# A change to a kernel

A Trainium2 kernel in raw Bass. Each change is traced through the code before it is run; then its result is given, and at the end why.

## The inputs

From the reference program:

~~~python
kernel_name = 'mk_sandwich_d1_jaxref_r4_cadaa4'
_drawn_inputs = setup_inputs
def setup_inputs(seed: int=0):
    np.random.seed(seed)
    _w = jnp.asarray
    def _L0_attn_setup():
        import math
        import jax, jax.numpy as jnp
        import numpy as np
        D_MODEL = 512
        NUM_HEADS = 16
        D_HEAD = D_MODEL // NUM_HEADS
        THETA = 10000.0
        def _rope_tables(seq_len, d_head):
            idx = jnp.arange(0, d_head, 2, dtype=jnp.float32)
            inv_freq = THETA ** (-idx / d_head)
            angles = jnp.arange(seq_len, dtype=jnp.float32)[:, None] * inv_freq[None, :]
            return (jnp.cos(angles), jnp.sin(angles))
        def _apply_rope(x, cos, sin):
            B, H, S, d = x.shape
            xp = x.reshape(B, H, S, d // 2, 2)
            xe, xo = (xp[..., 0], xp[..., 1])
            rot = jnp.stack([xe * cos - xo * sin, xe * sin + xo * cos], axis=-1)
            return rot.reshape(B, H, S, d)
        key = jax.random.key(seed)
        k_x, k_q, k_k, k_v, k_o = jax.random.split(key, 5)
        std = math.sqrt(2.0 / (D_MODEL + D_MODEL))
        x = jax.random.normal(k_x, (4, 512, D_MODEL), dtype=jnp.float32)
        Wq = jax.random.normal(k_q, (D_MODEL, D_MODEL), dtype=jnp.float32) * std
        Wk = jax.random.normal(k_k, (D_MODEL, D_MODEL), dtype=jnp.float32) * std
        Wv = jax.random.normal(k_v, (D_MODEL, D_MODEL), dtype=jnp.float32) * std
        Wo = jax.random.normal(k_o, (D_MODEL, D_MODEL), dtype=jnp.float32) * std
        return {'x': x, 'Wq': Wq, 'Wk': Wk, 'Wv': Wv, 'Wo': Wo}
    _L0_attn_in = _L0_attn_setup()
    def _L0_ffn_setup():
        import jax, jax.numpy as jnp
        import numpy as np
        E = 64
        K = 8
        D = 512
        F = 128
        FS = 128
        key = jax.random.key(seed)
        ks = jax.random.split(key, 9)
        s = 0.02
        return {'x': jax.random.normal(ks[0], (2, 256, D), jnp.float32), 'router_w': jax.random.normal(ks[1], (E, D), jnp.float32) * s, 'Wg': jax.random.normal(ks[2], (E, F, D), jnp.float32) * s, 'Wu': jax.random.normal(ks[3], (E, F, D), jnp.float32) * s, 'Wd': jax.random.normal(ks[4], (E, D, F), jnp.float32) * s, 'Wsg': jax.random.normal(ks[5], (FS, D), jnp.float32) * s, 'Wsu': jax.random.normal(ks[6], (FS, D), jnp.float32) * s, 'Wsd': jax.random.normal(ks[7], (D, FS), jnp.float32) * s, 'Wse': jax.random.normal(ks[8], (1, D), jnp.float32) * s}
    _L0_ffn_in = _L0_ffn_setup()
    _d = {'L0_attn_x': _L0_attn_in['x'], 'L0_attn_Wq': _L0_attn_in['Wq'], 'L0_attn_Wk': _L0_attn_in['Wk'], 'L0_attn_Wv': _L0_attn_in['Wv'], 'L0_attn_Wo': _L0_attn_in['Wo'], 'L0_ffn_router_w': _L0_ffn_in['router_w'], 'L0_ffn_Wg': _L0_ffn_in['Wg'], 'L0_ffn_Wu': _L0_ffn_in['Wu'], 'L0_ffn_Wd': _L0_ffn_in['Wd'], 'L0_ffn_Wsg': _L0_ffn_in['Wsg'], 'L0_ffn_Wsu': _L0_ffn_in['Wsu'], 'L0_ffn_Wsd': _L0_ffn_in['Wsd'], 'L0_ffn_Wse': _L0_ffn_in['Wse']}
    _x0 = _d['L0_attn_x']
    _d['L0_attn_x'] = jax.random.normal(jax.random.fold_in(jax.random.key(seed), 1), (4, 512, 512), dtype=_x0.dtype)
    del _x0
    return _d
def setup_inputs(seed=0):
    import zlib
    import numpy as np
    out = dict(_drawn_inputs(seed))
    spreads = {}
    factors = {}
    for name, (base, spread) in spreads.items():
        noise = np.random.default_rng([zlib.crc32(name.encode()), seed]).standard_normal(out[name].shape)
        drawn = base * np.exp(spread * noise) if base else spread * noise
        out[name] = jnp.asarray(drawn.astype(out[name].dtype))
    for name, factor in factors.items():
        out[name] = (out[name] * factor).astype(out[name].dtype)
    return out
~~~

## The kernel

This version passes the check below. Parts that the changes do not touch are left out, as marked.

~~~python
from contextlib import ExitStack
import numpy as np
import concourse.bass as bass
from concourse import mybir
FP32 = mybir.dt.float32
FP16 = mybir.dt.float16
INT32 = mybir.dt.int32
ACT = mybir.ActivationFunctionType
ALU = mybir.AluOpType
AX = mybir.AxisListType
P = 128
B, S, D = 4, 512, 512
H, DH = 16, 32
E, K, F = 64, 8, 128
THETA = 10000.0
EPS = 1e-5
TB = S // P
TILES = B * TB
DC = D // P
HG = P // DH
G = H // HG
QKV = 3 * P
GATEUP = 2 * F
MASKED = -1.0e38
SCALE = float(DH) ** -0.5
WCOLS = DC * GATEUP + D
NW = 8
XROW = D + E
HIGH = (B * S * K + E * (P - 1)) // P + 1
RING = 16
STEPPED = tuple(m for m in range(B * S // P * K) if m % 2 == 1)
DEEP = 6
TABLES = 3
COLS = HIGH + 2 * DEEP
LATE = 3
EARLY = TILES - LATE
HEAD = DEEP + 2
FILL_A = {3: 0, 4: 1, 5: 3, 6: 4, 7: 6, 8: 8, 9: 9, 10: 11, 11: 12, 12: 14}
HIDE_AFTER = {n: i - 1 for i, n in FILL_A.items()}
FILL_B = {4: 2, 6: 5, 7: 7, 9: 10, 11: 13, 12: 15}
BLOCKS = G * TB
ATT = B * BLOCKS
LEAD_PROJ = 4
LEAD_QKT = 2
ON_ACT = 3
FIRST_STEPS = [("xt", 0), ("xt", 1), ("proj", 0), ("xt", 2), ("proj", 1), ("xt", 3), ("proj", 2), ("qkt", 0),
               ("proj", 3), ("qkt", 1)]
NOWHERE = TABLES * B * S
SUM_ON_PE = tuple(i for i in range(TILES) if i not in (0, 3, 5, 8, 10, 13, 15))
ADD_AT = {i: (i - 3,) for i in range(3, TILES - 1)}
ADD_AT.update({TILES - 1: (TILES - 4, TILES - 3), TILES: (TILES - 2,), TILES + 1: (TILES - 1,)})
NORM_X_AT = (BLOCKS - 6, BLOCKS - 5, BLOCKS - 3, BLOCKS - 2)
def sandwich_kernel(nc, x, wqkv, wo, router, experts, rope, mask, ident, before, ones, upto, below,
                    steps, count, token, out):
    ctx = ExitStack()
    with ctx:
        def sb(name, shape, dtype=FP32):
            return ctx.enter_context(nc.sbuf_tensor(name, shape, dtype))
        def sem(name):
            return ctx.enter_context(nc.semaphore(name))
        x_sb = sb("x_sb", [P, TILES, D])
        attn_t = sb("attn_t", [P, TILES, G, P])
        x2_t = sb("x2_t", [P, DC, B * S])
        wo_sb = sb("wo_sb", [P, G, D])
        router_sb = sb("router_sb", [P, DC, E + 1])
        rope_sb = sb("rope_sb", [P, TB, 2 * DH])
        mask_sb = sb("mask_sb", [P, S])
        ident_sb = sb("ident_sb", [P, P])
        before_sb = sb("before_sb", [P, P])
        ones_sb = sb("ones_sb", [P, P])
        upto_sb = sb("upto_sb", [E, E])
        below_sb = sb("below_sb", [E, E])
        steps_sb = sb("steps_sb", [E, TB * B])
        count_sb = sb("count_sb", [P, HIGH + 1])
        count_h = sb("count_h", [P, HIGH], FP16)
        token_sb = sb("token_sb", [P, TILES])
        logits = sb("logits", [P, TILES, E + 1])
        stats = sb("stats", [P, TILES, 6])
        moments = sb("moments", [P, TILES, 2])
        rstd = sb("rstd", [P, TILES])
        small = sb("small", [P, 4, 8])
        top = sb("top", [P, TILES, K])
        rt = sb("rt", [P, 5, TILES])
        slot_i = sb("slot_i", [P, TILES, K], INT32)
        part_i = sb("part_i", [P, 2, TILES, K], INT32)
        low_1 = sb("low_1", [P, RING, P], FP16)
        n_col = sb("n_col", [E, 4])
        n_cmp = sb("n_cmp", [E, TILES])
        ends_i = sb("ends_i", [1, E], INT32)
        pairs_i = sb("pairs_i", [1, 2], INT32)
        weights_i = sb("weights_i", [1, COLS], INT32)
        ring_i = sb("ring_i", [1, COLS // DEEP, DEEP + 2], INT32)
        col_i = sb("col_i", [1, COLS], INT32)
        token_i = sb("token_i", [P, COLS], INT32)
        idx = sb("idx", [P, DEEP, 2], INT32)
        first_i = sb("first_i", [P, HEAD], INT32)
        big = sb("big", [P, NW * WCOLS])
        wqkv_sb = big[:, 0:DC * G * QKV].rearrange("p (c g n) -> p c g n", c=DC, g=G)
        x_t = big[:, 6144:8192].rearrange("p (c n) -> p c n", c=DC)
        qk_t = big[:, 8192:10240].rearrange("p (a o n) -> p a o n", a=2, o=2)
        w_ring = big[:, :].rearrange("p (r n) -> p r n", r=NW)
        work = sb("work", [P, 5120])
        probs = work[:, 0:2048].rearrange("p (a n) -> p a n", a=4)
        rden = work[:, 2048:2176].rearrange("p (h d) -> p h d", h=HG)
        rden_t = work[:, 2176:2304]
        roped = work[:, 3072:3584].rearrange("p (a n) -> p a n", a=2)
        rope_cos = work[:, 3584:3840]
        rope_sin = work[:, 3840:4096]
        xn = work[:, 4096:5120].rearrange("p (a n) -> p a n", a=2)
        delta = work[:, 2048:3072].rearrange("p (a n) -> p a n", a=2)
        rows_t = work[:, 1152:2176].rearrange("p (a c n) -> p a c n", a=2, c=DC)
        gate = work[:, 3200:3456].rearrange("p (a n) -> p a n", a=2)
        hidden = work[:, 3456:3712].rearrange("p (a n) -> p a n", a=2)
        hidden_t = work[:, 3712:3968].rearrange("p (a n) -> p a n", a=2)
        late_gate = work[:, 2432:2432 + LATE * F].rearrange("p (a n) -> p a n", a=LATE)
        late_hidden = work[:, 2816:2816 + LATE * F].rearrange("p (a n) -> p a n", a=LATE)
        late_turned = work[:, 768:768 + LATE * F].rearrange("p (a n) -> p a n", a=LATE)
        qkv_all = sb("qkv_all", [P, 2 * TB * QKV])
        qkv = qkv_all[:, :].rearrange("p (a t n) -> p a t n", a=2, t=TB)
        chosen = qkv_all[:, 0:1024].rearrange("p (t e) -> p t e", e=E)
        earlier = qkv_all[:, 1024:2048 + E].rearrange("p (t e) -> p t e", e=E)
        table_f = qkv_all[:, 0:HIGH]
        table_z = qkv_all[:, HIGH:2 * HIGH]
        high_1 = qkv_all[:, 1024:1024 + RING * (HIGH + 1) // 2].bitcast(FP16).rearrange("p (a n) -> p a n", a=RING)
        stepped_f = qkv_all[:, 384:384 + HIGH + 1]
        step_d = qkv_all[:, 640:640 + HIGH]
        step_at = work[:, 640:640 + TILES * K].rearrange("p (t k) -> p t k", k=K)
        slot_f = work[:, 0:P].rearrange("p (t k) -> p t k", k=K)
        part_f = work[:, P:3 * P].rearrange("p (a t k) -> p a t k", a=2, k=K)
        n_rep = qkv_all[0:E, 2496:2496 + P]
        past_end = qkv_all[0:E, 2624:2624 + HIGH]
        prob_e = wo_sb[:, 0:2, :].rearrange("p a n -> p (a n)").rearrange("p (t e) -> p t e", e=E)
        slots = wo_sb[:, 2:4, :].rearrange("p a n -> p (a n)").rearrange("p (t e) -> p t e", e=E)
        unchosen = work[:, 384:512].rearrange("p (a e) -> p a e", a=2)
        top_e = work[:, 512:512 + TILES * K].rearrange("p (t k) -> p t k", k=K)
        probs_t = x2_t[:, 0:2, :].rearrange("p c n -> p (c n)").rearrange("p (a h k n) -> p a h k n", a=2, h=HG, k=TB)
        zeros = x2_t[:, 2:4, :]
        x2_flat = x2_t[:, :, :].rearrange("p c n -> p (c n)")
        rows = [x2_t[:, q // 2, q % 2 * XROW:(q % 2 + 1) * XROW] for q in range(DEEP)]
        y_sb = [x2_t[:, DC - 1, q * D:(q + 1) * D] for q in range(DC - 1)] + \
            [x2_t[:, c, (DC - 1) * D:DC * D] for c in range(DEEP - DC + 1)]
        y_shared = attn_t[:, :, :, :].rearrange("p t g n -> p t (g n)")
# ... lines 143 to 147 left out
        def table_of(q):
            return (q + 1) % TABLES
        def sums_of(i):
            return sums[i // TB][:, i % TB, :, :]
        neg_max = sb("neg_max", [P, 4])
        den = sb("den", [P, 4])
        x2_rows = nc.dram_tensor("x2_rows", (B * S, XROW), FP32).ap()
        all_sums = nc.dram_tensor("sum_rows", (TABLES * B * S, D), FP32).ap()
        sum_rows = [all_sums[p * B * S:(p + 1) * B * S, :] for p in range(TABLES)]
        all_sums_v = all_sums.rearrange("(s t p) d -> p t s d", s=TABLES, p=P)
        ps = ctx.enter_context(nc.psum_tensor("ps", [P, 8, 512], FP32))
# ... lines 159 to 166 left out
        NIN = 14
# ... lines 168 to 172 left out
        s_eps = sem("s_eps")
        s_ln = sem("s_ln")
        s_std = sem("s_std")
        s_rstd = sem("s_rstd")
# ... lines 177 to 244 left out
        s_xg_ps = sem("s_xg_ps")
        s_xg = sem("s_xg")
# ... lines 247 to 269 left out
        def y_bank(i):
            return ps[:, 7 if i == 0 else (6, 0, 1)[i % 3], :]
        def shared_y_bank(i):
            return ps[:, {TILES - 2: 6, TILES - 1: 7}.get(i, 5), :]
        def sum_bank(i):
            return ps[:, 4 + SUM_ON_PE.index(i) % 4, :]
        block = ctx.enter_context(nc.Block())
        x_v = x.rearrange("(t p) d -> p t d", p=P)
# ... lines 278 to 280 left out
        LOADS = [(ident_sb[:, :], ident), (rope_sb[:, :, :], rope),
# ... lines 282 to 286 left out
        def every_batch(body):
            for b in range(B):
                body(b, b == B - 1)
        @block.sync
        def _(sp):
            sp.dma_start(x_sb[:, 0, :], x_v[:, 0, :]).then_inc(s_x0[0], 16)
            sp.dma_start(ident_sb[:, :], ident).then_inc(s_in[I_IDENT], 16)
            sp.dma_start(x_sb[:, 1, :], x_v[:, 1, :]).then_inc(s_x0[1], 16)
            sp.dma_start(wqkv_sb[:, :, 0, :], wqkv[:, :, 0, :]).then_inc(s_in[I_WQKV0], 16)
            for t in range(2, TB):
                sp.dma_start(x_sb[:, t, :], x_v[:, t, :]).then_inc(s_x0[t], 16)
            sp.dma_start(*LOADS[I_ROPE]).then_inc(s_in[I_ROPE], 16)
            for b in range(1, B):
                sp.dma_start(x_sb[:, b * TB:(b + 1) * TB, :], x_v[:, b * TB:(b + 1) * TB, :]).then_inc(s_xin[b], 16)
            sp.dma_start(*LOADS[I_MASK]).then_inc(s_in[I_MASK], 16)
            sp.dma_start(wqkv_sb[:, :, 1, :], wqkv[:, :, 1, :]).then_inc(s_wqkv1, 16)
            sp.dma_start(wqkv_sb[:, :, 2:G, :], wqkv[:, :, 2:G, :]).then_inc(s_in[I_WQKV], 16)
            for i in range(I_WO, len(LOADS)):
                sp.dma_start(*LOADS[i]).then_inc(s_in[i], 16)
            sp.wait_ge(s_attn, ATT)
            for r in range(NW - 1):
                sp.dma_start(w_ring[:, r, :], experts[r]).then_inc(s_wl[r], 16)
            sp.dma_start(w_ring[:, NW - 1, :], experts[E]).then_inc(s_ws, 16)
            for i in range(TILES):
                sp.wait_ge(s_x2, i + 1)
                sp.dma_start(x2_v[:, i, 0:D], xn[:, i % 2, :]).then_inc(s_x2d[i % 2], 16)
            sp.wait_ge(s_comb, TILES)
            with nc.allow_non_contiguous_dma(reason="64 weights beside each row"):
                sp.dma_start(x2_v[:, :, D:XROW], prob_e).then_inc(s_combd, 16)
            for r in range(NW - 1):
                sp.wait_ge(s_wl[r], 16)
                sp.sem_inc(s_ready, 1)
            def keep_shared(lo, hi):
                sp.wait_ge(s_sy, hi)
                sp.dma_start(sums_v[0][:, lo:hi, :], y_shared[:, lo:hi, :]).then_inc(s_ysh, 16)
            sp.wait_ge(s_scatter[0], 32)
            keep_shared(0, 6)
            keep_shared(6, EARLY)
            sp.wait_ge(s_sdn, TILES)
            sp.dma_start(w_ring[:, NW - 1, :], experts[NW - 1]).then_inc(s_wl[NW - 1], 16)
            keep_shared(EARLY, TILES)
            sp.wait_ge(s_wl[NW - 1], 16)
            sp.sem_inc(s_ready, 1)
            sp.wait_ge(s_tables, 4)
            with sp.Fori(0, E // NW - 1) as j:
                for r in range(NW):
                    end = sp.value_load(ends_i[0:1, bass.ts(j * NW + r, 1)], min_val=1, max_val=HIGH)
                    sp.wait_ge(s_dn, end)
                    sp.dma_start(w_ring[:, r, :], experts[j * NW + (r + NW)]).then_inc(s_wl[r], 16)
                    if r >= 2:
                        sp.wait_ge(s_wl[r - 2], (j + 2) * 16)
                        sp.sem_inc(s_ready, 1)
                for r in range(NW - 2, NW):
                    sp.wait_ge(s_wl[r], (j + 2) * 16)
                    sp.sem_inc(s_ready, 1)
            sp.wait_ge(s_routed, 1)
            for i in range(TILES):
                sp.dma_start(sums_of(i), all_sums_v[:, i, :, :]).then_inc(s_sums[i], 16)
            for i in range(TILES):
                sp.wait_ge(s_fin, i + 1)
                sp.dma_start(out_v[:, i, :], x_sb[:, i, :]).then_inc(s_out, 16)
            sp.wait_ge(s_out, 16 * TILES)
        @block.gpsimd
        def _(pool):
# ... lines 351 to 370 left out
                pool.wait_ge(s_rope, n + 1)
            pool.memset(zeros, 0.0).then_inc(s_zero, 1)
            pool.wait_ge(s_in[I_ROPE], 16)
            rope_tile(0, 0, 0)
            rope_tile(1, 0, 1)
            rope_tile(2, 0, 2)
            rope_tile(3, 0, 3)
            pool.wait_ge(s_zero, 1)
            pool.wait_ge(s_in[I_WQKV], 16)
            for p in range(TABLES):
                for half in range(2):
                    pool.dma_start(sums_v[p][:, 8 * half:8 * half + 8, :],
                                   zeros.rearrange("p c n -> p (c n)").rearrange("p (t n) -> p t n", n=D)).then_inc(s_scatter[p], 16)
            def batch(b, last):
                for i in range(BLOCKS - (LEAD_PROJ if last else 0)):
                    rope_tile(b * BLOCKS + (i + LEAD_PROJ), (i // TB + 1) % G, i % TB)
            every_batch(batch)
            for i in range(TILES + 4):
                if i < TILES:
                    pool.wait_ge(s_stat, i + 1)
                    pool.tensor_tensor(out=x_sb[:, i, :], in0=x_sb[:, i, :], in1=delta[:, i % 2, :],
                                       op=ALU.add).then_inc(s_x1, 1)
                if i == 0:
                    pool.memset(earlier[:, 0, :], 0.0).then_inc(s_first, 1)
                if i >= 4:
                    k = i - 4
                    pool.wait_ge(s_chosen, k + 1)
                    if k == 0:
                        pool.wait_ge(s_first, 1)
                    else:
                        pool.wait_ge(s_prefix, k)
                    pool.tensor_tensor(out=earlier[:, k + 1, :], in0=earlier[:, k, :], in1=chosen[:, k, :],
                                       op=ALU.add).then_inc(s_prefix, 1)
            def gather(q, at):
                pool.indirect_dma_start(rows[q], None, x2_rows,
                                        bass.IndirectOffsetOnAxis(ap=at, axis=0)).then_inc(s_gather[q], 16)
            def scatter(q):
                p = table_of(q)
                pool.indirect_dma_start(all_sums, bass.IndirectOffsetOnAxis(ap=idx[:, q, 1:2], axis=0), y_sb[q],
                                        None, bounds_check=last_sum, oob_is_err=False,
                                        compute_op=ALU.add).then_inc(s_scatter[p], 16)
            last_sum = pool.to_reg(TABLES * B * S - 1)
            for p in range(2):
                pool.wait_ge(s_x2d[p], 16 * (TILES // 2))
            pool.wait_ge(s_combd, 16)
            pool.wait_ge(s_tables, 4)
            full = pool.value_load(pairs_i[0:1, 0:1], min_val=(B * S * K // P + DEEP - 2) // DEEP - 1,
                                   max_val=(HIGH + DEEP - 2) // DEEP - 1)
            pool.wait_ge(s_sgu, EARLY)
            pool.wait_ge(s_head, 1)
            for t in range(DEEP + 1):
                if t >= DEEP:
                    pool.wait_ge(s_xg_ps, t - DEEP + 1)
                    pool.wait_ge(s_weight, t - DEEP + 1)
                gather(t % DEEP, first_i[:, t:t + 1])
            def pass_tile(j, c, gathers):
                t = j * DEEP + (c + 1)
                if gathers:
                    pool.wait_ge(s_idx, t)
                    pool.wait_ge(s_xg_ps, t + 1)
                    pool.wait_ge(s_weight, t + 1)
                    pool.sem_inc(s_issue, 1)
                    gather((c + 1) % DEEP, idx[:, (c + 1) % DEEP, 0:1])
                pool.wait_ge(s_y, t)
                pool.wait_ge(s_scatter[table_of(c)], (j * 2 + (c // TABLES + 2)) * 16)
                pool.sem_inc(s_issue, 1)
                scatter(c)
            with pool.Fori(0, full) as j:
                for c in range(DEEP):
                    pass_tile(j, c, True)
            for c in range(DEEP):
                pass_tile(full, c, c < 2)
            pool.wait_ge(s_y, full * DEEP + (DEEP + 1))
            pool.wait_ge(s_scatter[table_of(0)], (full * 2 + 4) * 16)
            pool.sem_inc(s_issue, 1)
            scatter(0)
            for q in range(DEEP):
                pool.wait_ge(s_gather[q], (full + (2 if q < 3 else 1)) * 16)
                pool.sem_inc(s_issue, 1)
            pool.wait_ge(s_xg_ps, full * DEEP + (DEEP + 3))
            pool.sem_inc(s_issue, 1)
            pool.wait_ge(s_weight, full * DEEP + (DEEP + 2))
            pool.sem_inc(s_issue, 1)
            for p in range(TABLES):
                pool.wait_ge(s_scatter[p], (full * 2 + (5 if p == table_of(0) else 4)) * 16)
                pool.sem_inc(s_issue, 1)
            pool.sem_inc(s_routed, 1)
        @block.scalar
        def _(act):
            eps = small[:, 0, 3:4]
            act.wait_ge(s_eps, 1)
            for t in range(TB):
                act.wait_ge(s_ln, t + 1)
                act.activation(rstd[:, t:t + 1], moments[:, t, 1:2], ACT.Sqrt, bias=eps).then_inc(s_std, 1)
            def evac_xt(b4, t, bank):
                act.wait_ge(s_xt_ps, b4 + t + 1)
                act.activation(x_t[:, :, bass.ts(t, P)], bank.rearrange("p (c n) -> p c n", c=DC),
                               ACT.Copy).then_inc(s_xt, 1)
            def evac_qkv(n, g, t, bank):
                act.wait_ge(s_qkv_ps, n + 1)
                act.activation(qkv[:, g % 2, t, :], bank[:, 0:QKV], ACT.Copy).then_inc(s_qkv, 1)
            for kind, t in FIRST_STEPS:
                if kind == "xt":
                    evac_xt(0, t, first_xt_bank[t])
                if kind == "proj":
                    evac_qkv(t, 0, t, first_qkv_bank[t])
            for b in range(1, B):
                act.wait_ge(s_ln, TB + b)
                act.activation(rstd[:, b * TB:(b + 1) * TB], moments[:, b * TB:(b + 1) * TB, 1], ACT.Sqrt, bias=eps).then_inc(s_std, 1)
            def exp(k, qt, h):
                n = (qt + 1) * P
                act.wait_ge(s_masked, k * HG + (h + 1))
                if k > 0:
                    act.wait_ge(s_turned, k * HG - (HG - 1 - h))
                    if h == 0:
                        act.wait_ge(s_rden, k)
                act.activation(probs[:, h, 0:n], s_bank[h][:, 0:n], ACT.Exp, bias=neg_max[:, h:h + 1],
                               scale=-1.0, accum_out=den[:, h:h + 1]).then_inc(s_exp, 1)
            def evac_pt(k, i, h):
                qt = i % TB
                act.wait_ge(s_turned, k * HG + (h + 1))
                act.activation(probs_t[:, i % 2, h, 0:qt + 1, :],
                               pt_bank[h % 2].rearrange("p (k n) -> p k n", k=TB)[:, 0:qt + 1, :],
                               ACT.Copy).then_inc(s_pt, 1)
            def evac_rden(k):
                act.wait_ge(s_rden_ps, k + 1)
                if k > 0:
                    act.wait_ge(s_attn, k)
                act.activation(rden_t, rden_bank, ACT.Copy).then_inc(s_rden_t, 1)
            for h in range(HG):
                exp(0, 0, h)
            def batch(b, last):
                for i in range(BLOCKS):
                    k = b * BLOCKS + i
                    evac_pt(k, i, 0)
                    evac_pt(k, i, 1)
                    if i >= BLOCKS - TB and not last:
                        evac_xt((b + 1) * TB, i % TB, qkv_bank)
                    evac_pt(k, i, 2)
                    evac_rden(k)
                    if i + 1 < BLOCKS or not last:
                        for h in range(HG):
                            exp(b * BLOCKS + (i + 1), (i + 1) % TB, h)
                    if i < BLOCKS - TB or not last:
                        evac_qkv(b * BLOCKS + (i + LEAD_PROJ), (i // TB + 1) % G, i % TB, qkv_bank)
            every_batch(batch)
            def write_row(r):
                act.wait_ge(s_nmr, r + 1)
                if r >= 2:
                    act.wait_ge(s_x2d[r % 2], 16 * (r // 2))
                    act.wait_ge(s_x2t_ps, r - 1)
                act.activation(xn[:, r % 2, :], x_sb[:, r, :], ACT.Identity, bias=small[:, r % 4, 7:8],
                               scale=small[:, r % 4, 6:7]).then_inc(s_x2, 1)
            for i in range(TILES + 3):
                if i < TILES:
                    act.wait_ge(s_var_y, i + 1)
                    act.activation(small[:, i % 4, 2:3], small[:, i % 4, 1:2], ACT.Sqrt, bias=eps).then_inc(s_std_y, 1)
                if 1 <= i <= TILES:
                    r = i - 1
                    act.wait_ge(s_var_x, r + 1)
                    act.activation(small[:, r % 4, 6:7], small[:, r % 4, 5:6], ACT.Sqrt, bias=eps).then_inc(s_std_x, 1)
                if i == 2:
                    for p in range(TABLES):
                        act.wait_ge(s_scatter[p], 32)
                if i == TILES:
                    write_row(i - 1)
                if 2 <= i < TILES + 2:
                    k = i - 2
                    act.wait_ge(s_x2t_ps, k + 1)
                    act.activation(x2_t[:, :, bass.ts(k, P)], ps[:, 2 + k % 2, :].rearrange("p (c n) -> p c n", c=DC),
                                   ACT.Copy).then_inc(s_x2t, 1)
                if i >= 3:
                    k = i - 3
                    act.wait_ge(s_log_ps, k + 1)
                    act.activation(logits[:, k, :], ps[:, 4 + k % 2, 0:E + 1], ACT.Copy).then_inc(s_log, 1)
                if 1 <= i < TILES:
                    write_row(i - 1)
            act.wait_ge(s_log, TILES)
            act.activation(rt[:, 4, :], logits[:, :, E], ACT.Exp, scale=-1.0).then_inc(s_e2, 1)
            act.wait_ge(s_neg, TILES)
            act.wait_ge(s_y_ps, TILES)
# ... lines 552 to 554 left out
            def steps_of(n):
                for m in range(n * K, (n + 1) * K):
                    if m in STEPPED:
                        if m >= RING:
                            act.wait_ge(s_one_used, m - RING + 1)
                        act.activation(high_1[:, m % RING, :], count_sb[:, :], ACT.Sign,
                                       bias=step_at[:, n, m % K:m % K + 1]).then_inc(s_step, 1)
# ... lines 562 to 571 left out
            def shared_hidden(k):
                act.wait_ge(s_sht, k + 1)
                if k < EARLY:
                    if k >= 2:
                        act.wait_ge(s_sdn, k - 1)
                    act.activation(hidden_t[:, k % 2, :], ps[:, 4, 0:P], ACT.Copy).then_inc(s_shte, 1)
                else:
                    act.activation(late_turned[:, k - EARLY, :], ps[:, 4, 0:P], ACT.Copy).then_inc(s_shte, 1)
            def shared_y(k):
                act.wait_ge(s_sdn, k + 1)
                if k == 0:
                    act.wait_ge(s_sigmoid, 1)
                act.activation(y_shared[:, k, :], shared_y_bank(k), ACT.Copy, scale=rt[:, 4, k:k + 1]).then_inc(s_sy, 1)
            def share_weights(lo, hi):
                act.wait_ge(s_e1, 1)
                act.wait_ge(s_share, 1)
                for i in range(lo, hi):
                    act.activation(prob_e[:, i, :], prob_e[:, i, :], ACT.Copy, scale=rt[:, 3, i:i + 1]).then_inc(s_comb, 1)
# ... lines 590 to 607 left out
            def turned(t, p):
                need = act.value_load(weights_i[0:1, bass.ts(t, 1)], min_val=1, max_val=E)
                act.wait_ge(s_ready, need)
                act.wait_ge(s_xg_ps, t + 1)
                act.activation(rows_t[:, p, :, :], ps[:, p, :].rearrange("p (c n) -> p c n", c=DC),
                               ACT.Copy).then_inc(s_xg, 1)
            def silu(t, p):
                act.wait_ge(s_gu, t + 1)
                act.activation(gate[:, p, :], ps[:, 2 + p, 0:F], ACT.Silu).then_inc(s_gate, 1)
# ... lines 617 to 632 left out
            with act.Fori(0, quads) as j:
                for c in range(DEEP):
                    t = j * DEEP + (c + 1)
                    turned(t + 2, (c + 1) % 2)
                    silu(t + 1, c % 2)
            act.preload_act_table(ACT.Sqrt)
            for i in range(TILES + 1):
                if i < TILES:
                    act.wait_ge(s_lnb, i + 1)
                    act.activation(rstd[:, i:i + 1], moments[:, i, 1:2], ACT.Sqrt, bias=small[:, 0, 3:4]).then_inc(s_lnf, 1)
                if i >= 1:
                    k = i - 1
                    act.wait_ge(s_lnd, k + 1)
                    total = sum_bank(k) if k in SUM_ON_PE else sums_of(k)[:, 0, :]
                    act.activation(sums_of(k)[:, 0, :], total, ACT.Identity, bias=moments[:, k, 0:1],
                                   scale=rstd[:, k:k + 1]).then_inc(s_norm, 1)
        @block.tensor
        def _(pe):
            def xt(b4, t, bank):
                pe.wait_ge(s_xn, b4 + t + 1)
                if b4 > 0:
                    pe.wait_ge(s_qkv, b4 * G + t)
                for c in range(DC):
                    mm = pe.transpose(bank[:, bass.ts(c, P)], xn[:, t % 2, bass.ts(c, P)], ident_sb[:, :])
                mm.then_inc(s_xt_ps, 1)
            def proj(n, g, t, bank, after_xt=None):
                if after_xt is not None:
                    pe.wait_ge(s_xt, after_xt + t + 1)
                else:
                    pe.wait_ge(s_qkv, n)
                for c in range(DC):
                    mm = pe.matmul(bank[:, 0:QKV], x_t[:, c, bass.ts(t, P)], wqkv_sb[:, c, g % G, :],
                                   start=(c == 0), stop=(c == DC - 1))
                mm.then_inc(s_qkv_ps, 1)
            def qkt(n, t, k):
                pe.wait_ge(s_rope, n + 1)
                if n < LEAD_QKT:
                    pe.wait_ge(s_qkv, TB - 1)
                if n > 0:
                    pe.wait_ge(s_qkt, n)
                if k is not None and k > 0:
                    pe.wait_ge(s_attn, k)
                for c in range(2):
                    mm = pe.transpose(turn_bank[:, bass.ts(c, P)], roped[:, t % 2, bass.ts(c, P)], ident_sb[:, :])
                mm.then_inc(s_qkt_ps, 1)
            def score(k, i):
# ... lines 679 to 686 left out
                for h in range(HG):
                    rows_h = slice(DH * h, DH * (h + 1))
                    mm = pe.matmul(s_bank[h][:, 0:n], qk_t[rows_h, g % 2, 0, bass.ts(qt, P)], qk_t[rows_h, g % 2, 1, 0:n],
                                   start=True, stop=True)
                mm.then_inc(s_scored, 1)
            pe.wait_ge(s_in[I_IDENT], 16)
# ... lines 693 to 703 left out
            def turn(k, i, h):
# ... lines 705 to 714 left out
                for c in range(qt + 1):
                    mm = pe.transpose(pt_bank[h % 2][:, bass.ts(c, P)], probs[:, h, bass.ts(c, P)], ident_sb[:, :])
                mm.then_inc(s_turned, 1)
            def turn_rden(k, qkts):
                pe.wait_ge(s_rden, k + 1)
                pe.wait_ge(s_qkt, qkts)
                if k > 0:
                    pe.wait_ge(s_attn, k)
                pe.transpose(rden_bank, rden[:, :, :].rearrange("p h d -> p (h d)"), ident_sb[:, :]).then_inc(s_rden_ps, 1)
            def weigh(k, i):
                g, qt = divmod(i, TB)
# ... lines 726 to 734 left out
            def project_part(i, g):
                if i == 0 and g == 0:
                    pe.wait_ge(s_qkv, ATT)
                    pe.wait_ge(s_in[I_WO], 16)
                mm = pe.matmul(y_bank(i), attn_t[:, i, g, :], wo_sb[:, g, :], start=(g == 0), stop=(g == G - 1))
                if g == G - 1:
                    mm.then_inc(s_y_ps, 1)
            def batch(b, last):
                for i in range(BLOCKS):
                    k = b * BLOCKS + i
                    turn(k, i, 0)
                    turn(k, i, 1)
                    if i + LEAD_QKT < BLOCKS or not last:
                        qkt(b * BLOCKS + (i + LEAD_QKT), (i + LEAD_QKT) % TB, k)
                    if i + 1 < BLOCKS or not last:
                        score(b * BLOCKS + (i + 1), (i + 1) % BLOCKS)
                    if i >= BLOCKS - TB and not last:
                        xt((b + 1) * TB, i % TB, qkv_bank)
                    if i == TB:
# ... lines 754 to 756 left out
                    turn_rden(k, b * BLOCKS + min(i + LEAD_QKT + 1, BLOCKS) if last else b * BLOCKS + (i + LEAD_QKT + 1))
                    if k > 0 and (i < BLOCKS - TB or not last):
                        proj(b * BLOCKS + (i + LEAD_PROJ), (i // TB + 1) % G, i % TB, qkv_bank,
                             after_xt=(b + 1) * TB if i >= BLOCKS - TB else None)
# ... lines 761 to 767 left out
            def project(i):
                if i >= 4:
                    pe.wait_ge(s_stat, i - 2)
                for g in range(G):
                    project_part(i, g)
            def turn_x2(i):
                pe.wait_ge(s_x2, i + 1)
                if i >= 2:
                    pe.wait_ge(s_x2t, i - 1)
                for c in range(DC):
                    mm = pe.transpose(ps[:, 2 + i % 2, bass.ts(c, P)], xn[:, i % 2, bass.ts(c, P)], ident_sb[:, :])
                mm.then_inc(s_x2t_ps, 1)
            def route(i):
                pe.wait_ge(s_x2t, i + 1)
                if i >= 2:
                    pe.wait_ge(s_log, i - 1)
                for c in range(DC):
                    mm = pe.matmul(ps[:, 4 + i % 2, 0:E + 1], x2_t[:, c, bass.ts(i, P)], router_sb[:, c, :],
                                   start=(c == 0), stop=(c == DC - 1))
                mm.then_inc(s_log_ps, 1)
# ... lines 788 to 803 left out
            def shared_turn(i):
                if i < EARLY:
                    pe.wait_ge(s_shid, i + 1)
                else:
                    pe.wait_ge(s_late, i - EARLY + 1)
                if i >= 1:
                    pe.wait_ge(s_shte, i)
                if i == 0:
                    pe.wait_ge(s_log, TILES)
                h = hidden[:, i % 2, :] if i < EARLY else late_hidden[:, i - EARLY, :]
                pe.transpose(ps[:, 4, 0:P], h, ident_sb[:, :]).then_inc(s_sht, 1)
            def shared_down(i):
                pe.wait_ge(s_shte, i + 1)
                if 1 <= i < TILES - 2:
                    pe.wait_ge(s_sy, i)
                h = hidden_t[:, i % 2, :] if i < EARLY else late_turned[:, i - EARLY, :]
                pe.matmul(shared_y_bank(i), h, w_ring[:, NW - 1, DC * GATEUP:WCOLS],
                          start=True, stop=True).then_inc(s_sdn, 1)
            tables = ps[:, 7, :]
            def rows_of_tile(half):
                pe.wait_ge(s_in[I_BEFORE], 16)
                pe.wait_ge(s_stat, TILES - 2 + half)
                pe.wait_ge(s_chosen, 8 * half + 8)
                mine = chosen[:, 8 * half:8 * half + 8, :].rearrange("p t e -> p (t e)")
                pe.matmul(ps[:, half, :], before_sb[:, :], mine, start=True, stop=False)
            def rows_ahead(half):
                pe.wait_ge(s_in[I_ONES], 16)
                pe.wait_ge(s_prefix, 8 * half + 8)
                ahead = earlier[:, 8 * half:8 * half + 8, :].rearrange("p t e -> p (t e)")
                pe.matmul(ps[:, half, :], ones_sb[:, :], ahead, start=False, stop=False)
            def count_rows():
                pe.wait_ge(s_in[I_ONES], 16)
                pe.wait_ge(s_prefix, TILES)
                pe.matmul(tables[0:E, 0:1], earlier[:, TILES, :], ones_sb[:, 0:1], start=True, stop=True).then_inc(s_cnt_ps, 1)
            def place_rows():
                for i in (I_UPTO, I_BELOW):
                    pe.wait_ge(s_in[i], 16)
                pe.wait_ge(s_cnt, 1)
                pe.matmul(tables[0:E, 8:9], upto_sb[:, :], n_col[:, 1:2], start=True, stop=True)
                pe.matmul(tables[0:1, 16:16 + E], n_col[:, 1:2], upto_sb[:, :], start=True, stop=True).then_inc(s_ends_ps, 1)
                for half in range(2):
                    below_8 = below_sb[:, :].rearrange("f (o e) -> f o e", o=1).broadcast_to([E, 8, E])
                    pe.matmul(ps[:, half, :], n_rep, below_8, start=False, stop=True).then_inc(s_slots_ps, 1)
            def tile_rows():
                pe.wait_ge(s_cnt, 2)
                pe.wait_ge(s_step_at, 1)
                pe.matmul(ps[0:1, 0, 0:HIGH], ones_sb[0:E, 0:1], past_end, start=True, stop=True).then_inc(s_row_ps, 1)
            def fill_table(n):
                for m in range(n * K, (n + 1) * K):
# ... lines 853 to 865 left out
                    project(i + 2)
                if i == TILES + 1:
                    turn_x2(i - 2)
                if i >= 3:
                    route(i - 3)
                if i == TILES:
                    rows_ahead(0)
                if 2 <= i <= TILES:
                    turn_x2(i - 2)
                if i == TILES - 1:
                    rows_of_tile(0)
            shared_up(0)
            count_rows()
            rows_of_tile(1)
            rows_ahead(1)
            place_rows()
            shared_up(1)
            slots_at = [pe.alloc_register(f"weights_slot{k}") for k in range(DEEP + 2)]
            def load_slots(j):
                pe.load(slots_at, ring_i[0:1, bass.ts(j, 1), :].rearrange("o j k -> o (j k)"))
            def slot_of(k):
                return pe.snap(slots_at[k], min_val=0, max_val=NW - 1)
            for i in range(1, EARLY):
                if i >= 2:
                    shared_up(i)
                shared_turn(i - 1)
                if i == 3:
                    tile_rows()
                if i in FILL_A:
                    fill_table(FILL_A[i])
                shared_down(i - 1)
                if i in FILL_B:
                    fill_table(FILL_B[i])
            def turn_rows(t, q, r):
                p = q % 2
                pe.wait_ge(s_gather[q], r)
                if not isinstance(t, int) or t >= 2:
                    pe.wait_ge(s_xg, t - 1)
                for c in range(DC):
                    mm = pe.transpose(ps[:, p, bass.ts(c, P)], rows[q][:, bass.ts(c, P)], ident_sb[:, :])
                mm.then_inc(s_xg_ps, 1)
            def up(t, p, slot):
                pe.wait_ge(s_xg, t + 1)
                for c in range(DC):
                    mm = pe.matmul(ps[:, 2 + p, 0:GATEUP], rows_t[:, p, c, :], w_ring[:, slot, c * GATEUP:(c + 1) * GATEUP],
                                   start=(c == 0), stop=(c == DC - 1))
                mm.then_inc(s_gu, 1)
            def turn_hidden(t, p):
                pe.wait_ge(s_hid, t + 1)
                pe.transpose(ps[:, 4, 0:P], hidden[:, p, :], ident_sb[:, :]).then_inc(s_ht_ps, 1)
            def down(t, p, slot):
                pe.wait_ge(s_ht, t + 1)
                pe.matmul(ps[:, 5 + p, :], hidden_t[:, p, :], w_ring[:, slot, DC * GATEUP:WCOLS],
                          start=True, stop=True).then_inc(s_dn, 1)
            pe.sem_inc(s_dn, 1)
            shared_up(13)
            shared_turn(12)
            shared_up(14)
            shared_down(12)
            pe.wait_ge(s_tables, 4)
            quads = pe.value_load(pairs_i[0:1, 1:2], min_val=(B * S * K // P + DEEP - 2) // DEEP,
                                  max_val=(HIGH + DEEP - 2) // DEEP)
            load_slots(0)
            turn_rows(0, 0, 16)
            shared_up(15)
            pe.wait_ge(s_late, 2)
            up(0, 0, slot_of(0))
            shared_turn(13)
            turn_rows(1, 1, 16)
            shared_down(13)
            shared_turn(14)
            pe.wait_ge(s_shte, TILES - 1)
            turn_hidden(0, 0)
            up(1, 1, slot_of(1))
            shared_down(14)
            pe.wait_ge(s_sy, TILES - 2)
            down(0, 0, slot_of(0))
            shared_turn(15)
            turn_rows(2, 2, 16)
            pe.wait_ge(s_late, LATE)
            shared_down(15)
            pe.wait_ge(s_sy, TILES - 1)
            with pe.Fori(0, quads) as j:
                for c in range(DEEP):
                    t = j * DEEP + (c + 1)
                    turn_rows(t + 2, (c + 3) % DEEP, (j + (1 + (c + 3) // DEEP)) * 16)
                    turn_hidden(t, (c + 1) % 2)
                    up(t + 1, c % 2, slot_of(c + 2))
                    down(t, (c + 1) % 2, slot_of(c + 1))
                load_slots(j + 1)
            for n, i in enumerate(SUM_ON_PE):
                pe.wait_ge(s_sums[i], 16)
                if n >= 4:
                    pe.wait_ge(s_norm, SUM_ON_PE[n - 4] + 1)
                for p in range(TABLES):
                    mm = pe.matmul(sum_bank(i), ident_sb[:, :], sums_of(i)[:, p, :], start=(p == 0), stop=(p == TABLES - 1))
                mm.then_inc(s_sum_ps, 1)
        @block.vector
        def _(dve):
            dve.memset(small[:, 0, 3:4], EPS).then_inc(s_eps, 1)
            def moments_of_tile(m):
                dve.bn_stats(stats[:, m, :], x_sb[:, m, :]).then_inc(s_moments, 1)
            def norm_x(b4, t):
                m = b4 + t
                if b4 > 0 or t >= 2:
                    dve.wait_ge(s_xt_ps, m - 1)
                dve.tensor_scalar(xn[:, t % 2, :], x_sb[:, m, :], moments[:, m, 0:1], rstd[:, bass.ts(m, 1)],
                                  ALU.subtract, ALU.mult).then_inc(s_xn, 1)
            def take_qkt(n, g, t):
                dve.wait_ge(s_qkt_ps, n + 1)
                dve.tensor_copy(qk_t[:, g % 2, :, bass.ts(t, P)],
                                turn_bank.rearrange("p (o n) -> p o n", o=2)).then_inc(s_qkt, 1)
            def scale_tile(t):
                dve.wait_ge(s_std, t + 1)
                dve.reciprocal(rstd[:, t:t + 1], rstd[:, t:t + 1]).then_inc(s_rstd, 1)
                dve.wait_ge(s_rstd, t + 1)
                norm_x(0, t)
            for t in range(TB):
                dve.wait_ge(s_x0[t], 16)
                moments_of_tile(t)
                dve.wait_ge(s_moments, t + 1)
                dve.bn_aggr(moments[:, t, :], stats[:, t, :]).then_inc(s_ln, 1)
                if t >= 1:
                    dve.wait_ge(s_ln, t)
                    scale_tile(t - 1)
            dve.wait_ge(s_ln, TB)
            scale_tile(TB - 1)
            for b in range(1, B):
                if b == B - 1:
                    take_qkt(0, 0, 0)
                dve.wait_ge(s_xin[b], 16)
                for m in range(b * TB, (b + 1) * TB):
                    moments_of_tile(m)
                for m in range(b * TB, (b + 1) * TB):
                    dve.wait_ge(s_moments, m + 1)
                    ins = dve.bn_aggr(moments[:, m, :], stats[:, m, :])
                ins.then_inc(s_ln, 1)
            for t in range(1, LEAD_QKT):
                take_qkt(t, 0, t)
            dve.wait_ge(s_std, TB + B - 1)
            dve.reciprocal(rstd[:, TB:TILES], rstd[:, TB:TILES]).then_inc(s_rstd, 1)
            dve.wait_ge(s_rstd, TB + 1)
            dve.wait_ge(s_ln, TB + B - 1)
            dve.wait_ge(s_in[I_MASK], 16)
            def masked(k, qt, h):
                if h == 0:
                    dve.wait_ge(s_scored, k + 1)
                n = (qt + 1) * P
                sc = s_bank[h][:, 0:n]
                dve.tensor_tensor_reduce(sc, sc, mask_sb[:, S - n:S], -SCALE, 3.0e38, ALU.add, ALU.min,
                                         neg_max[:, h:h + 1]).then_inc(s_masked, 1)
            def invert(k):
                dve.wait_ge(s_exp, (k + 1) * HG)
                if k > 0:
                    dve.wait_ge(s_rden_ps, k)
                dve.reciprocal(rden[:, :, :], den[:, :].rearrange("p (h o) -> p h o", o=1).broadcast_to([P, HG, DH])
                               ).then_inc(s_rden, 1)
            def evac_pt(k, i):
                qt, h = i % TB, HG - 1
                dve.wait_ge(s_turned, (k + 1) * HG)
                dve.tensor_copy(probs_t[:, i % 2, h, 0:qt + 1, :],
                                pt_bank[h % 2].rearrange("p (k n) -> p k n", k=TB)[:, 0:qt + 1, :]).then_inc(s_pt_dve, 1)
            def weighted(b, k, i):
                g, qt = divmod(i, TB)
                dve.wait_ge(s_av, k + 1)
                dve.tensor_tensor(out=attn_t[:, b * TB + qt, g, :], in0=av_bank, in1=rden_t,
                                  op=ALU.mult).then_inc(s_attn, 1)
            for h in range(HG):
                masked(0, 0, h)
            invert(0)
            def batch(b, last):
                for i in range(BLOCKS):
                    k = b * BLOCKS + i
                    more = i + 1 < BLOCKS or not last
                    k1, q1 = b * BLOCKS + (i + 1), (i + 1) % TB
                    if i + LEAD_QKT < BLOCKS or not last:
                        j = i + LEAD_QKT
                        take_qkt(b * BLOCKS + j, j // TB % G, j % TB)
                    if more:
                        masked(k1, q1, 0)
                        masked(k1, q1, 1)
                    evac_pt(k, i)
                    if more:
                        masked(k1, q1, 2)
                        masked(k1, q1, 3)
                    weighted(b, k, i)
                    if more:
                        invert(k1)
                    if i in NORM_X_AT and not last:
                        norm_x((b + 1) * TB, NORM_X_AT.index(i))
            every_batch(batch)
            dve.wait_ge(s_in[I_COUNT], 16)
            dve.tensor_copy(count_h[:, :], count_sb[:, 0:HIGH]).then_inc(s_own, 1)
            own = [1]
            def step(ins):
                own[0] += 1
                ins.then_inc(s_own, 1)
                dve.wait_ge(s_own, own[0])
            def mark(ins):
                own[0] += 1
                ins.then_inc(s_own, 1)
                return own[0]
            for i in range(TILES + 4):
                y_in, x_in, l_in = i < TILES, 1 <= i <= TILES, i >= 4
                r, k = i - 1, i - 4
                small_y, small_x = small[:, i % 4, :], small[:, r % 4, :]
                if y_in:
                    dve.wait_ge(s_y_ps, i + 1)
                    y_stats = mark(dve.bn_stats(stats[:, i, :], y_bank(i)))
                if l_in:
                    dve.wait_ge(s_log, k + 1)
                    tops = mark(dve.max(top[:, k, :], logits[:, k, 0:E]))
                if y_in:
                    dve.wait_ge(s_own, y_stats)
                    dve.bn_aggr(small_y[:, 0:2], stats[:, i, :]).then_inc(s_var_y, 1)
                if x_in:
                    dve.wait_ge(s_x1, r + 1)
                    x_stats = mark(dve.bn_stats(stats[:, r, :], x_sb[:, r, :]))
                if l_in:
                    dve.wait_ge(s_own, tops)
# ... lines 1086 to 1107 left out
            def highest(n):
                return top[:, :, 0:1].broadcast_to([P, TILES, n])
# ... lines 1110 to 1137 left out
            def shared_hide(i):
                dve.wait_ge(s_silu, i + 1)
                if i >= 2:
                    dve.wait_ge(s_sht, i - 1)
                bank = ps[:, 6 if i == 0 else 2 + i % 2, 0:GATEUP]
                dve.tensor_tensor(out=hidden[:, i % 2, :], in0=gate[:, i % 2, :], in1=bank[:, F:GATEUP],
                                  op=ALU.mult).then_inc(s_shid, 1)
# ... lines 1145 to 1204 left out
            def tokens(lo, hi):
                step(dve.tensor_copy(stepped_f[:, lo:hi + 1], ps[:, 7, lo:hi + 1]))
                step(dve.tensor_tensor(out=step_d[:, lo:hi], in0=stepped_f[:, lo + 1:hi + 1], in1=stepped_f[:, lo:hi],
                                       op=ALU.subtract))
                step(dve.scalar_tensor_tensor(out=table_f[:, lo:hi], in0=step_d[:, lo:hi], scalar=0.5, in1=ps[:, 6, lo:hi],
                                              op0=ALU.mult, op1=ALU.add))
                step(dve.tensor_scalar(table_z[:, lo:hi], table_f[:, lo:hi], 0.0, float(NOWHERE + 1), ALU.is_equal, ALU.mult))
                return dve.scalar_tensor_tensor(out=token_i[:, lo:hi], in0=table_f[:, lo:hi], scalar=-1.0,
                                                in1=table_z[:, lo:hi], op0=ALU.add, op1=ALU.add)
# ... lines 1214 to 1219 left out
            def shared_late(i):
                dve.wait_ge(s_silu, i + 1)
                bank = ps[:, 7 if i == TILES - 1 else 2 + i % 2, 0:GATEUP]
                dve.tensor_tensor(out=late_hidden[:, i - EARLY, :], in0=late_gate[:, i - EARLY, :], in1=bank[:, F:GATEUP],
                                  op=ALU.mult).then_inc(s_late, 1)
            def stage_gather(t, q):
                dve.tensor_scalar(idx[:, q, 0:1], token_i[:, bass.ts(t, 1)], B * S - 1, None, ALU.min).then_inc(s_idx, 1)
            def expert_of(t):
                return dve.value_load(col_i[0:1, bass.ts(t, 1)], min_val=0, max_val=E - 1)
            def weight(t, q, r):
                col = expert_of(t)
                dve.wait_ge(s_gather[q], r)
                dve.tensor_scalar(wcol[:, q % 2:q % 2 + 1], rows[q][:, D:XROW][:, bass.ts(col, 1)], 1.0, None,
                                  ALU.mult).then_inc(s_weight, 1)
            def hide(t, p):
                dve.wait_ge(s_gate, t + 1)
                dve.wait_ge(s_weight, t + 1)
                dve.scalar_tensor_tensor(out=hidden[:, p, :], in0=gate[:, p, :], scalar=wcol[:, p:p + 1],
                                         in1=ps[:, 2 + p, F:GATEUP], op0=ALU.mult, op1=ALU.mult).then_inc(s_hid, 1)
            def take_y(t, q, r):
                dve.wait_ge(s_dn, t + 2)
                dve.wait_ge(s_scatter[table_of(q)], r)
                if q == 2:
                    dve.wait_ge(s_ysh, 48)
                dve.tensor_scalar(idx[:, q, 1:2], token_i[:, bass.ts(t, 1)], table_of(q) * B * S, None, ALU.add)
                dve.tensor_scalar(y_sb[q], ps[:, 5 + q % 2, :], 1.0, None, ALU.mult).then_inc(s_y, 1)
            def take_hidden(t, p):
                dve.wait_ge(s_ht_ps, t + 1)
                dve.tensor_scalar(hidden_t[:, p, :], ps[:, 4, 0:P], 1.0, None, ALU.mult).then_inc(s_ht, 1)
# ... lines 1249 to 1271 left out
            def total_of(i):
                if i in SUM_ON_PE:
                    dve.wait_ge(s_sum_ps, SUM_ON_PE.index(i) + 1)
                    return sum_bank(i)
                y = sums_of(i)[:, 0, :]
                dve.wait_ge(s_sums[i], 16)
                step(dve.tensor_tensor(out=y, in0=y, in1=sums_of(i)[:, 1, :], op=ALU.add))
                step(dve.tensor_tensor(out=y, in0=y, in1=sums_of(i)[:, 2, :], op=ALU.add))
                return y
            for i in range(TILES + 2):
# ... lines 1282 to 1290 left out
                for k in ADD_AT.get(i, ()):
                    dve.wait_ge(s_norm, k + 1)
                    dve.tensor_tensor(out=x_sb[:, k, :], in0=x_sb[:, k, :], in1=sums_of(k)[:, 0, :],
                                      op=ALU.add).then_inc(s_fin, 1)
def _constants():
# ... lines 1296 to 1316 left out
def kernel(L0_attn_x, L0_attn_Wq, L0_attn_Wk, L0_attn_Wv, L0_attn_Wo, L0_ffn_router_w, L0_ffn_Wg, L0_ffn_Wu,
# ... lines 1318 to 1320 left out
    def chunks(w):
        w = np.asarray(w)
        return w.T.reshape(-1, P, w.shape[0]).transpose(1, 0, 2)
# ... lines 1324 to 1339 left out
    args = [nc.dram_tensor(n, a.shape, mybir.dt.from_np(a.dtype), kind="ExternalInput").ap() for n, a in arrays.items()]
    out = nc.dram_tensor("out", (B * S, D), FP32, kind="ExternalOutput").ap()
# ... lines 1342 to 1345 left out
~~~

## The check

Each version is built for the chip and then run in the instruction-level simulator with its race detector on. The run must end, and the outputs must be finite and agree with the reference within bounds. A version can fail by a data race, a semaphore race, a deadlock, NaN or inf, wrong values, a read of memory that it has not written, or a refusal by the build. The simulator fills memory that was never written with NaN and refuses most reads of bytes that still belong to an earlier tile. The race detector takes semaphore waits and drains, with what follows from them, as order. Queue order serves between TensorE's matmuls and transposes, except in the row-tile case below; on another engine it does not order a compute instruction's write after an earlier compute instruction's read, whatever the distance. It also counts as data races, when nothing orders them, two engines on one PSUM bank and 32-partition quadrant, reads included; two matmuls from different row tiles of one tiling mode into one bank and quadrant; and two Pool instructions in which different Q7 cores both read or both write the same 16 partitions, the cores being counted from each operand's start partition. A wait on an engine's compute instruction covers its earlier compute instructions. Most reads of SBUF or PSUM bytes last written under another tensor's name are refused, padding included.

## Change 1, to the kernel above

~~~diff
--- before.py
+++ after.py
@@ -46,9 +46,10 @@
 FIRST_STEPS = [("xt", 0), ("xt", 1), ("proj", 0), ("xt", 2), ("proj", 1), ("xt", 3), ("proj", 2), ("qkt", 0),
                ("proj", 3), ("qkt", 1)]
 NOWHERE = TABLES * B * S
-SUM_ON_PE = tuple(i for i in range(TILES) if i not in (0, 3, 5, 8, 10, 13, 15))
+SUM_ON_PE = tuple(i for i in range(TILES) if i not in (0, 1, 5, 10, 15))
 ADD_AT = {i: (i - 3,) for i in range(3, TILES - 1)}
 ADD_AT.update({TILES - 1: (TILES - 4, TILES - 3), TILES: (TILES - 2,), TILES + 1: (TILES - 1,)})
+UNTIL_SUMS = 14
 NORM_X_AT = (BLOCKS - 6, BLOCKS - 5, BLOCKS - 3, BLOCKS - 2)
 def sandwich_kernel(nc, x, wqkv, wo, router, experts, rope, mask, ident, before, ones, upto, below,
                     steps, count, token, out):
@@ -458,6 +459,7 @@
         @block.scalar
         def _(act):
             eps = small[:, 0, 3:4]
+            act.preload_act_table(ACT.Sqrt)
             act.wait_ge(s_eps, 1)
             for t in range(TB):
                 act.wait_ge(s_ln, t + 1)
@@ -953,6 +955,8 @@
                     up(t + 1, c % 2, slot_of(c + 2))
                     down(t, (c + 1) % 2, slot_of(c + 1))
                 load_slots(j + 1)
+            for _ in range(UNTIL_SUMS):
+                pe.matmul(ps[:, 7, :], ident_sb[:, :], x_sb[:, 0, :], start=True, stop=True)
             for n, i in enumerate(SUM_ON_PE):
                 pe.wait_ge(s_sums[i], 16)
                 if n >= 4:
@@ -985,11 +989,8 @@
                 moments_of_tile(t)
                 dve.wait_ge(s_moments, t + 1)
                 dve.bn_aggr(moments[:, t, :], stats[:, t, :]).then_inc(s_ln, 1)
-                if t >= 1:
-                    dve.wait_ge(s_ln, t)
-                    scale_tile(t - 1)
-            dve.wait_ge(s_ln, TB)
-            scale_tile(TB - 1)
+                dve.wait_ge(s_ln, t + 1)
+                scale_tile(t)
             for b in range(1, B):
                 if b == B - 1:
                     take_qkt(0, 0, 0)
~~~

### Trace

1. Hunks in order.
 - `SUM_ON_PE` goes from tiles 1,2,4,6,7,9,11,12,14 to 2,3,4,6,7,8,9,11,12,13,14. It feeds `sum_bank` (banks 4..7), `s_sum_ps`, `s_norm`, and the branches in `total_of` and in the ScalarE tail.
 - `UNTIL_SUMS = 14` is a new constant.
 - `act.preload_act_table(ACT.Sqrt)` becomes the first ScalarE instruction. It names no buffer.
 - 14 matmuls are added on TensorE between the `quads` loop and the sums. They write `ps[:, 7, :]`, read `ident_sb` and `x_sb[:, 0, :]`, and increment nothing.
 - On VectorE, `scale_tile(t)` now runs in the trip of tile t instead of the next trip. It touches `s_ln`, `s_std`, `s_rstd`, `s_xn`, `xn`.

2. New banks by index: tile 2→4, 3→5, 4→6, 6→7, 7→4, 8→5, 9→6, 11→7, 12→4, 13→5, 14→6. May TensorE rewrite a bank that is still being read? For n≥4 it waits `s_norm, SUM_ON_PE[n - 4] + 1`. At n=4 (tile 7, bank 4) it waits for 3, which is tile 2's normalisation and the last read of that bank. At n=7 (tile 11, bank 7) it waits for 7, tile 6. At n=10 (tile 14, bank 6) it waits for 10, tile 9. VectorE's read of a tile's bank feeds the statistics that come before its normalisation: `s_lnb`, `s_lnf`, `s_lnd`, then `s_norm`. So each reuse is covered.

3. Can those waits close a cycle? VectorE reaches `total_of(7)` needing `s_sum_ps` ≥5. That needs TensorE n=4, which needs `s_norm` ≥3. `ADD_AT[6] = (3,)` already made VectorE wait for `s_norm` ≥4 in trip 6. The same comparison for the others:
 - Tile 8 needs 4, and trip 7 waited for 5.
 - Tile 9 needs 5, and trip 8 waited for 6.
 - Tile 11 needs 7, and trip 10 waited for 8.
 - Tiles 12, 13 and 14 need 8, 9 and 10, and trips 11, 12 and 13 waited for 9, 10 and 11.
 No cycle appears. Lines 1282-1290, which place `total_of`, are left out. The schedule bounds them, though: in trip 15, `ADD_AT` waits for `s_norm` ≥14. ScalarE gives that only after `s_lnb` ≥15, so the statistics of tile 14 are issued by trip 15 at the latest. The lag is at most one trip, and the margins above survive it.

4. Tile 1 moves to VectorE and tiles 3, 8, 13 move to TensorE. For tile 1, `total_of` waits `s_sums[1]`, adds tables 1 and 2 in place through `step` (each add waited), and ScalarE takes `sums_of(1)[:, 0, :]`. For tile 3, TensorE waits `s_sums[3]` and accumulates three tables with `start=(p == 0)`. ScalarE later overwrites `sums_of(3)[:, 0, :]`, which TensorE read. ScalarE waits `s_lnd`, which VectorE gives after `s_sum_ps` ≥2, so that write is ordered.

5. Are the new matmuls legal? The stationary operand is fp32 [128,128], the moving one fp32 [128,512]. The output is 512 fp32 in one bank, the limit the Trainium skill gives in its PSUM page. Each uses `start=True`, so no accumulation bits from earlier work matter. No group is open in bank 7: the loop's groups lie in banks 0, 1, 2, 3, 4, 5 and 6.

6. Who else touches bank 7 at that moment? The earlier users are the routing tables read by VectorE, `shared_late(15)`, and `shared_y(15)` on ScalarE, which also reads the bank in `shared_gate(15)`.
 - Tables: TensorE waited `s_tables, 4`, and `s_late, LATE` covers the later read in `tokens`.
 - `shared_late(15)`, and the Silu of `shared_gate(15)` that it waits for: TensorE waited `s_late, LATE`.
 - `shared_y(15)`: TensorE waits only `s_sy, TILES - 1`, that is 15, before the loop. Is the sixteenth read ordered before the new write?
 `take_y` with q=2 waits `s_ysh, 48`, and the third `keep_shared` issues its DMA after `s_sy` ≥16. TensorE in the loop waits on later VectorE results (`s_hid`, `s_ht`), with at least 22 trips of six tiles. The read is therefore ordered before the loop ends.

7. Does any reader of bank 7 run beside the 14 matmuls? In the loop and its tail ScalarE reads banks 0/1 (`turned`) and 2/3 (`silu`). VectorE reads 2/3 (`hide`), 4 (`take_hidden`) and 5/6 (`take_y`). The next reader of bank 7 is tile 6's total, after `s_sum_ps` ≥4. The first sum into bank 7 comes later on the same TensorE queue, which serves as order. No collision is found.

8. Who wrote `x_sb[:, 0, :]` last before the read? GpSimd's add with `s_x1`. VectorE waited `s_x1, r + 1`, and TensorE later waited on VectorE results, so the read sees finished, finite bytes. `x_sb` is a tensor of its own, and `ident_sb` is loaded once.

9. Who writes `x_sb[:, 0, :]` next? VectorE, under `ADD_AT[3] = (0,)`. Its visible wait is `s_norm, 1`. Tile 0 does not use TensorE, and ScalarE's normalisation of tile 0 needs only `s_lnd` ≥1, tile 0, and `s_lnb` ≥2, tiles 0 and 1. Both are now VectorE tiles, so this wait says nothing about TensorE. Could the write race with the warm-up reads?

10. On VectorE's own queue, `total_of(2)` waits `s_sum_ps, 1`. That increment sits on tile 2's last matmul, issued after the 14. The Trainium skill's TensorE page states that matmuls start and complete in program order, so the wait covers the warm-up reads. By step 3's lag bound, the statistics of tile 2 are issued by trip 3, ahead of the `ADD_AT` lines at the end of that trip. The race closes there.

11. VectorE start-up. Trip 0: `bn_aggr` raises `s_ln` to 1. VectorE waits 1, ScalarE's Sqrt raises `s_std` to 1, the reciprocal raises `s_rstd` to 1, and `norm_x(0, 0)` follows. Trip 2: `norm_x` waits `s_xt_ps` ≥1. Could that starve ScalarE, whose fourth Sqrt now waits for `s_ln` 4 issued after it? ScalarE evacuates nothing before that Sqrt, so `xt` 0 must not depend on an evacuation. `xt(0, ...)` waits only `s_xn` ≥1 when `b4` is 0, and the identity load. Trip 3 waits `s_xt_ps` ≥2. By then ScalarE has its fourth Sqrt, and `("xt", 1)` precedes any `proj` in `FIRST_STEPS`. Lines 693-703 are left out, but `xt` itself shows its waits.

12. The removed `s_ln` waits for t and TB are replaced by `s_ln, t + 1` before `moments[:, t]` is read. `xn[:, t % 2]` is reused only after `s_xt_ps` ≥t-1. The totals are unchanged: `s_ln` 4, `s_rstd` 4, `s_xn` 4. So the later waits on `TB + b` and `TB + 1` keep their meaning.

13. The Sqrt preload precedes Sqrt activations and has the same form as the one before the final loop. It changes no data or semaphore.

14. No fault was found. The riskiest new access is the read of `x_sb[:, 0, :]` against VectorE's final add. It is closed by `dve.wait_ge(s_sum_ps, SUM_ON_PE.index(i) + 1)` for tile 2. What remains rests on the placement inside left-out lines. The forecast is that the version passes.

Verdict before the run: it passes the check (chance of passing: 90 in 100).

### Result

The version passed the check. It also gave the right result on a Trainium2 chip.

## Why change 1 passed

A near version failed with a data race:

~~~text
PsumBankConflict: PSUM bank conflict (core 0): PE WRITE(ps) and the earlier Activation READ(ps) both use PSUM bank 0, partitions 0-31, and nothing orders them: the earlier instruction is Activation instruction #1126 and engine PE is only synchronized with Activation instructions through #1125.
Prior Instruction I-3470 : ACT Activation wait:S[s_xg_ps]>=R[Activation_tmp_3467] out=[dt.float32@work_set+1152:[[5120, 128], [1, 512]]] in=[dt.float32@ps_set:[[4096, 128], [1, 512]], 0, 1, 0] func=ActivationFunctionType.Copy  update:S[s_xg]++1
[cut]
~~~

From that version to this one:

~~~diff
--- before.py
+++ after.py
@@ -460,4 +460,5 @@
         def _(act):
             eps = small[:, 0, 3:4]
+            act.preload_act_table(ACT.Sqrt)
             act.wait_ge(s_eps, 1)
             for t in range(TB):
@@ -956,5 +957,5 @@
                 load_slots(j + 1)
             for _ in range(UNTIL_SUMS):
-                pe.matmul(ps[:, 0, :], ident_sb[:, :], x_sb[:, 0, :], start=True, stop=True)
+                pe.matmul(ps[:, 7, :], ident_sb[:, :], x_sb[:, 0, :], start=True, stop=True)
             for n, i in enumerate(SUM_ON_PE):
                 pe.wait_ge(s_sums[i], 16)
@@ -989,9 +990,6 @@
                 dve.wait_ge(s_moments, t + 1)
                 dve.bn_aggr(moments[:, t, :], stats[:, t, :]).then_inc(s_ln, 1)
-                if t >= 1:
-                    dve.wait_ge(s_ln, t)
-                    scale_tile(t - 1)
-            dve.wait_ge(s_ln, TB)
-            scale_tile(TB - 1)
+                dve.wait_ge(s_ln, t + 1)
+                scale_tile(t)
             for b in range(1, B):
                 if b == B - 1:
~~~

The easiest break is the bank of the 14 added matmuls, which follow the `quads` loop with no wait. In the last trip's `c` = 5, TensorE runs `turn_rows(t + 2, ...)` into bank 0, and ScalarE copies it out in `turned(t + 2, (c + 1) % 2)`. The last `up(t + 1, ...)` waits for `s_xg` at t+2, which covers only `turned(t + 1)`; that final read needs t+3.

The near version wrote `ps[:, 0, :]`. Its message names a ScalarE Copy from the start of `ps` to `work` + 1152, which is `rows_t` with p = 0, and puts TensorE one ScalarE instruction short (#1125 against #1126). #1125 is likely `silu` of tile t, covered through `s_ht`. The writer is likely the first added matmul.

`ps[:, 7, :]` avoids this: no loop stage uses bank 7. Its late ScalarE reader, `shared_y(15)`, is ordered by `dve.wait_ge(s_ysh, 48)`, since the third store follows `s_sy` ≥ 16 and TensorE then waits on later VectorE results. `shared_late(15)` is covered by `pe.wait_ge(s_late, LATE)`.

The deciding rule, from the check and the message, is that two engines on one bank and quadrant need an order, a read included. The PSUM page reports the same collision as a hardware error.

The trace in hindsight. The forecast was right. Steps 6 and 7 decided it: they find bank 7's readers ordered and place `turned` in banks 0/1, exactly where the near version failed.

Step 6 is false in "The earlier users are the routing tables read by VectorE, `shared_late(15)`, and `shared_y(15)`": `y_bank(0)` and the attention's `qkv_bank` are also bank 7. VectorE's `bn_stats` reads `y_bank(0)` long before, so TensorE's later waits on VectorE cover that read, and `pe.wait_ge(s_qkv, ATT)` covers ScalarE's reads of `qkv_bank`.

Recounted and right: the eleven banks, the `s_norm` needs 3, 7 and 10, the 22 trips, and the start-up waits.

Steps 3 and 10 extend a bound from trip 15 to trip 3 over the left-out placement of `total_of`; step 11 leans on the left-out start of TensorE. The pass settles these doubts for the simulator, and the chip run gave the right result.

To carry over. When filler matmuls are added after a pipelined loop, list for their PSUM bank the last read by another engine and check that a TensorE wait covers it. The final trip's evacuation may have no wait behind it, because the wait that covered it belonged to the next trip.
